# A change to a kernel

A Trainium2 kernel in raw Bass. Each change is traced through the code before it is run; then its result is given, and at the end why.

## The inputs

From the reference program:

~~~python
kernel_name = 'mk_decoder_preln_d4_seqx_r8_1fc3be'
~~~

The reference program's inputs, by name, type and shape:

~~~text
x: float32 [4, 256, 256]
ctx_1024: float32 [4, 256, 128]
fside_BxS2xS2_0: float32 [4, 256, 256]
fside_BxSx2_0: float32 [4, 256, 2]
L0_attn_norm_w: float32 [256]
L0_attn_in_proj_w: float32 [6448, 256]
L0_attn_conv_w: float32 [3072, 4]
L0_attn_conv_b: float32 [3072]
L0_attn_dt_bias: float32 [48]
L0_attn_A_log: float32 [48]
L0_attn_D_param: float32 [48]
L0_attn_inner_norm_w: float32 [3072]
L0_attn_out_proj_w: float32 [256, 3072]
L0_attn_conv_state: float32 [1, 3072, 3]
L0_attn_ssm_state: float32 [1, 48, 128, 64]
L0_xattn_Wq: float32 [128, 128]
L0_xattn_bq: float32 [128]
L0_xattn_Wk: float32 [128, 128]
L0_xattn_bk: float32 [128]
L0_ffn_gate_w: float32 [256, 64]
L0_ffn_gate_proj: float32 [64, 256, 96]
L0_ffn_up_proj: float32 [64, 256, 96]
L0_ffn_down_proj: float32 [64, 96, 256]
L1_attn_Wq: float32 [256, 256]
L1_attn_bq: float32 [256]
L1_attn_Wk: float32 [256, 256]
L1_attn_bk: float32 [256]
L1_attn_Wv: float32 [256, 256]
L1_attn_bv: float32 [256]
L1_attn_Wo: float32 [256, 256]
L1_attn_bo: float32 [256]
L1_xattn_in_proj_w: float32 [256, 128]
L1_xattn_conv_w: float32 [256, 4]
L1_xattn_conv_b: float32 [256]
L1_xattn_x_proj_w: float32 [40, 256]
L1_xattn_dt_proj_w: float32 [256, 8]
L1_xattn_dt_proj_b: float32 [256]
L1_xattn_A_log: float32 [256, 16]
L1_xattn_D: float32 [256]
L1_ffn_weight: float32 [256, 256]
L1_ffn_bias: float32 [256]
L2_attn_Wq: float32 [256, 256]
L2_attn_Wk: float32 [64, 256]
L2_attn_Wv: float32 [64, 256]
L2_attn_Wo: float32 [256, 256]
L2_ffn_w_r: float32 [256]
L2_ffn_b_r: float32 []
L2_ffn_w1: float32 [256, 1024]
L2_ffn_b1: float32 [1024]
L2_ffn_w2: float32 [1024, 256]
L2_ffn_b2: float32 [256]
L3_attn_W_in: float32 [8224, 256]
L3_attn_W_out: float32 [256, 2048]
L3_attn_gamma: float32 [2048]
L3_attn_beta: float32 [2048]
L3_attn_D: float32 [32, 64]
L3_xattn_Wq: float32 [256, 256]
L3_xattn_Wkv: float32 [128, 512]
L3_xattn_Wout: float32 [256, 256]
L3_xattn_bout: float32 [256]
L3_ffn_wg: float32 [256, 8]
L3_ffn_w1: float32 [8, 128, 256]
L3_ffn_w2: float32 [8, 256, 128]
~~~

## The kernel

This version passes the check below. Parts that the changes do not touch are left out, as marked.

~~~python
from contextlib import ExitStack
import numpy as np
import concourse.bass as bass
from concourse import mybir
F32 = mybir.dt.float32
BF16 = mybir.dt.bfloat16
ALU = mybir.AluOpType
ACT = mybir.ActivationFunctionType
AX = mybir.AxisListType.X
P = 128
B = 4
S = 256
D = 256
KT = D // P
ST = S // P
NT = B * ST
CTX = 128
# ... lines 18 to 24 left out
class Stage:
    def __init__(self, nc, name):
        self.nc, self.name, self.stack, self.sems = nc, name, ExitStack(), []
# ... lines 28 to 34 left out
    def sbuf(self, name, shape, dtype=F32):
        return self.stack.enter_context(self.nc.sbuf_tensor(f"{self.name}_{name}", shape, dtype))
    def psum(self, name, shape, dtype=F32):
        return self.stack.enter_context(self.nc.psum_tensor(f"{self.name}_{name}", shape, dtype))
# ... lines 39 to 49 left out
    def link(instruction):
        count[0] += 1
        instruction.then_inc(sem, 1)
        engine.wait_ge(sem, count[0])
        return instruction
# ... lines 55 to 60 left out
def normalize(nc, g, loads=(), rms=False, early=None):
# ... lines 62 to 70 left out
        v_chain, var_ready, a_chain, rstd_ready, xn_ready, transposed, copied, added = st.sem(
            "v_chain", "var_ready", "a_chain", "rstd_ready", "xn_ready", "transposed", "copied", "added")
# ... lines 73 to 156 left out
def mamba2(nc, g):
    res, xT, ident, identb, maskT = g["res"], g["xT"], g["ident"], g["identb"], g["maskT"]
    I = g["in"]
    with Stage(nc, "l0w") as wst:
        w_in = wst.sbuf("w_in", [P, KT, 2 * L0_I + 2 * L0_N + L0_H])
        w_out = wst.sbuf("w_out", [P, L0_J, D])
        h0 = wst.sbuf("h0", [P, L0_I])
        chan = wst.sbuf("chan", [P, L0_J, 10])
        heads = wst.sbuf("heads", [L0_H, 2])
# ... lines 166 to 172 left out
            exp_done = st.sem("exp_done")
# ... lines 174 to 506 left out
def row3(rows, h, groups, n=3):
    at = 32 * (h % groups)
    return rows[at:at + n, h // groups, :]
def log_decays(nc, outs, rowsL, rowsR, heads, groups, identb, maskT, last_rows=()):
# ... lines 511 to 518 left out
        last = nc.tensor.matmul(out.rearrange("p (n c) -> p n c", c=P)[:, 0:3:2, :], identb[:, :],
                                maskT[:, None, :].broadcast_to([P, 2, P]), start=False, stop=True)
    return last
def context_mix(nc, g):
    res, xT, I = g["res"], g["xT"], g["in"]
    with Stage(nc, "l0xw") as wst:
        w = wst.sbuf("w", [CTX, 2, CTX])
        bias = wst.sbuf("bias", [CTX, 2])
        normalize(nc, g, [(w[:, :, :], I["l0x_w"]), (bias[:, :], I["l0x_b"]), (g["ctxT"][:, :, :], I["ctxT"])])
        with Stage(nc, "l0x") as st:
# ... lines 529 to 539 left out
            with st.block() as block:
# ... lines 541 to 576 left out
                def _(act):
                    for b in range(B + 1):
# ... lines 579 to 591 left out
                        if b < B:
# ... lines 593 to 595 left out
                            for n in range(KT):
                                nc.scalar.activation(att[:, b % 2, n, :], pE[:, b % 2, n, :], ACT.Exp,
                                                     bias=small[:, b % 2, 0, n:n + 1],
                                                     accum_out=small[:, b % 2, 1, n:n + 1]).then_inc(att_done, 1)
                @block.vector
                def _(dve):
                    link = in_order(dve, v_chain)
                    for b in range(B + 1):
# ... lines 604 to 612 left out
                        if b >= 1:
                            dve.wait_ge(mixed, b)
                            now = res4(res)[:, b - 1, :, :]
# ... lines 616 to 618 left out
def mixture(nc, g):
    res, xT, I = g["res"], g["xT"], g["in"]
    TOK = B * S
    with Stage(nc, "moe") as wst:
# ... lines 623 to 626 left out
        with Stage(nc, "moer") as st:
# ... lines 628 to 633 left out
            loaded, logits, v_chain, shifted, exp_done = st.sem("loaded", "logits", "v_chain", "shifted", "exp_done")
# ... lines 635 to 680 left out
        with nc.Fori(0, MOE_E // MOE_UNROLL) as turn, Stage(nc, "moee") as st:
            R, U = MOE_RING, MOE_UNROLL
            LAG = 3
# ... lines 684 to 704 left out
            (cast, wt_ready, g_done, u_done, g_read, u_read, exp_done, one_plus, ln_done, inv_done, gated, h_done,
             o_done, o_act, o_dve, used) = st.sem(
                "cast", "wt_ready", "g_done", "u_done", "g_read", "u_read", "exp_done", "one_plus", "ln_done",
                "inv_done", "gated", "h_done", "o_done", "o_act", "o_dve", "used")
            with st.block() as block:
# ... lines 710 to 764 left out
                def _(act):
                    nc.scalar.preload_act_table_set(EXP_LN)
                    for e in range(U + LAG):
                        if e < U:
# ... lines 769 to 774 left out
                            nc.scalar.activation(ex[:, e % 4, :], gb[:, e % 4, :], ACT.Exp,
                                                 scale=-1.0).then_inc(exp_done, 1)
                        if e >= LAG:
                            i = e - LAG
                            act.wait_ge(o_done, i + 1)
                            if i >= 2:
                                act.wait_ge(used, i - 1)
# ... lines 782 to 784 left out
                        if 1 <= e <= U:
# ... lines 786 to 791 left out
                            nc.scalar.activation(ex[:, i % 4, :], lx[:, i % 2, :], ACT.Exp,
                                                 scale=-1.0).then_inc(inv_done, 1)
                @block.vector
                def _(dve):
                    dve.wait_ge(wt_ready, 1)
                    for e in range(U + LAG):
                        if e < U:
# ... lines 799 to 803 left out
                            dve.wait_ge(exp_done, e + 1)
                            nc.vector.tensor_scalar(ex[:, e % 4, :], ex[:, e % 4, :], 1.0, MOE_BIG, ALU.add,
                                                    ALU.min).then_inc(one_plus, 1)
                        if e >= LAG:
# ... lines 808 to 812 left out
                            for t in range(NT):
# ... lines 814 to 817 left out
                                if i >= 1 and t == 0:
                                    dve.wait_ge(used, i)
# ... lines 820 to 822 left out
                            last.then_inc(used, 1)
# ... lines 824 to 837 left out
TOK = B * S
HALF = TOK // 2
PAIRS = ((0, 0), (0, 1), (1, 0), (1, 1), (0, 2), (2, 0))
def split3(nc, link, c, r, parts):
    link(nc.vector.tensor_copy(parts[0], c))
    link(nc.vector.tensor_tensor(r, c, parts[0], ALU.subtract))
# ... lines 844 to 851 stand in the diff
        qf = st.sbuf("qf", [P, 2, HALF])
        t1 = st.sbuf("t1", [P, HALF])
        rest = st.sbuf("rest", [P, HALF])
        parts = st.sbuf("parts", [P, 2, 3, HALF], BF16)
# ... lines 856 to 858 left out
        proj, taken, qf_done, split_done, v_chain, v_proj, v_done = st.sem(
            "proj", "taken", "qf_done", "split_done", "v_chain", "v_proj", "v_done")
        sent = st.sem("sent0", "sent1")
        def srcs(src, k, cols):
            return src[:, k, cols] if src.shape[1] > 1 else src[:, 0, cols]
# ... lines 864 to 870 stand in the diff
                    for weight, ps in ((w, pm), (ws, pw)):
                        if weight is None:
                            continue
                        kts = weight.shape[1]
# ... lines 875 to 878 left out
                for t in range(NT):
                    if t >= 2:
                        pe.wait_ge(v_done, t - 1)
                    kts = vw.shape[1]
                    for k in range(kts):
                        last = nc.tensor.matmul(pv[:, t % 2, 0:heads * hd], srcs(vsrc, k, slice(t * P, (t + 1) * P)),
                                                vw[:, k, :], start=(k == 0), stop=(k == kts - 1))
# ... lines 886 to 893 stand in the diff
                            act.wait_ge(split_done, u - 1)
                        nc.scalar.activation(qf[0:width, u % 2, :], pm[0:width, u % 2, :], ACT.Identity,
                                             bias=0.0 if bias is None else bias).then_inc(taken, 1)
                if vb is None:
                    for t in range(NT):
                        act.wait_ge(v_proj, t + 1)
                        nc.scalar.copy(vaug[:, t, :, 0:hd], pv[:, t % 2, 0:heads * hd].rearrange(
                            "p (h d) -> p h d", d=hd)).then_inc(v_done, 1)
# ... lines 902 to 911 stand in the diff
                        dve.wait_ge(proj, u + 1)
                        def table(a):
                            if a.shape[1] == S:
                                return a[0:width, None, :].broadcast_to([width, HALF // S, S])
                            return a[0:width, half * HALF:(half + 1) * HALF].rearrange("p (b s) -> p b s", s=S)
                        def by_s(a):
                            return a.rearrange("p (b s) -> p b s", s=S)
                        link(nc.vector.tensor_tensor(by_s(t1[0:width, :]), by_s(pm[0:width, u % 2, :]),
                                                     table(tables[0]), ALU.mult))
                        nc.vector.tensor_tensor(by_s(now), by_s(pw[0:width, u % 2, :]),
                                                table(tables[1]), ALU.mult).then_inc(taken, 1)
                        dve.wait_ge(taken, u + 1)
                        link(nc.vector.tensor_tensor(now, now, t1[0:width, :], ALU.add))
# ... lines 925 to 931 stand in the diff
                    for t in range(NT):
                        dve.wait_ge(v_proj, t + 1)
                        nc.vector.tensor_tensor(
                            vaug[:, t, :, 0:hd], pv[:, t % 2, 0:heads * hd].rearrange("p (h d) -> p h d", d=hd),
# ... lines 936 to 962 stand in the diff
        mrest = st.sbuf("mrest", [H, S])
        mparts = st.sbuf("mparts", [H, 2, 3, S], BF16)
        ex = st.sbuf("ex", [P, XR, ST, S])
        quad = st.sbuf("quad", [P, 2, S])
# ... lines 967 to 969 left out
        pA = st.psum("pA", [P, 2, 2, S])
        pS = st.psum("pS", [P, 2, ST, S])
        pV = st.psum("pV", [P, 2, 512])
        pX = st.psum("pX", [P, 512])
        pE = st.psum("pE", [P, 512])
# ... lines 975 to 983 stand in the diff
            return P if causal and t == 0 else S
        def quad_at(j, lag):
            q = (j - lag) // 4
            return q if (j - lag) % 4 == 0 and 0 <= q < B * NQ else None
        def batch_at(j, lag):
            u = (j - lag) // H
            return u if (j - lag) % H == 0 and 0 <= u < B else None
        with st.block() as block:
            @block.sync
            def _(sp):
                def load_stacks(u, *stacks, part=slice(0, 1), of=1):
# ... lines 995 to 1016 stand in the diff
                for u in range(B):
                    if u >= 2:
                        pool.wait_ge(used, (u - 1) * NQ)
                    nc.gpsimd.tensor_copy(vb[:, u % 2, :, :, 0:HD + 1], vaug[:, u * ST:(u + 1) * ST, :, :]
                                          ).then_inc(v_in, 1)
            @block.tensor
            def _(pe):
                def first_scores(at):
                    u, n = at // H, at % H
                    t, pair = n // (H // 2), n % (H // 2)
                    if n == 0:
                        pe.wait_ge(q_in[u], 16 * (6 if u < RING else 12))
                        pe.wait_ge(k_in[u], 16 * (7 if u < RING else 12))
                    if at >= 2:
# ... lines 1031 to 1038 stand in the diff
                    last.then_inc(scored, 1)
                def shifted_scores(at):
                    u, h = at // H, at % H
                    if h == 0:
                        pe.wait_ge(m_rows[u], 16 * 3)
                    if at >= 2:
                        pe.wait_ge(exp_done, at - 1)
# ... lines 1046 to 1052 left out
                    last.then_inc(scored2, 1)
                def outputs(at):
                    u, q = at // NQ, at % NQ
                    if q == 0:
                        pe.wait_ge(v_in, u + 1)
                    pe.wait_ge(exp_done, 4 * (at + 1))
                    if at >= 2:
                        pe.wait_ge(quad_copied, at - 1)
# ... lines 1061 to 1066 left out
                    last.then_inc(used, 1)
                def turn_quad(at):
                    pe.wait_ge(quad_copied, at + 1)
# ... lines 1070 to 1074 left out
                    last.then_inc(quad_turned, 1)
                def turn_max(u):
                    pe.wait_ge(maxed, (u + 1) * H)
                    if u >= 2:
                        pe.wait_ge(added, u - 1)
                    for t in range(ST):
                        last = nc.tensor.transpose(pE[0:H, t * P:(t + 1) * P], negm[:, u % 2, t, :], ident[:, :])
# ... lines 1082 to 1088 stand in the diff
                                                       o[:, u % 2, t, k * P:(k + 1) * P], ident[:, :])
                    last.then_inc(turned, 1)
                def project(u):
                    pe.wait_ge(oT_done, u + 1)
                    for t in range(ST):
# ... lines 1094 to 1097 left out
                for i in STEPS:
# ... lines 1099 to 1108 left out
                        turn_max(batch_at(i, H + MAX_AT))
                    if batch_at(j, O_AT) is not None:
                        turn_o(batch_at(j, O_AT))
                    if batch_at(j, PROJ_AT) is not None:
                        project(batch_at(j, PROJ_AT))
# ... lines 1114 to 1121 stand in the diff
                        act.wait_ge(scored2, at + 1)
                        if at >= XR and at % 4 == 0:
                            act.wait_ge(used, (at - XR) // 4 + 1)
                        if causal:
                            nc.scalar.activation(ex[:, at % XR, 0, :], pS[:, at % 2, 0, :], ACT.Exp, scale=scale)
                            nc.scalar.activation(ex[:, at % XR, 1, P:S], pS[:, at % 2, 1, P:S], ACT.Exp,
                                                 scale=scale).then_inc(exp_done, 1)
                        else:
                            nc.scalar.activation(ex[:, at % XR, :, :], pS[:, at % 2, :, :], ACT.Exp,
                                                 scale=scale).then_inc(exp_done, 1)
                    q = quad_at(at, OUT_AT + 1)
                    if q is not None:
                        act.wait_ge(used, q + 1)
# ... lines 1135 to 1140 stand in the diff
                        if u >= 1:
                            act.wait_ge(outp, u)
                        nc.scalar.copy(oT[:, :, :], pE[:, :].rearrange("p (k q) -> p k q", k=KT)).then_inc(oT_done, 1)
            @block.vector
            def _(dve):
                link = in_order(dve, v_chain)
                def maximum(at):
                    u, n = at // H, at % H
                    t, pair = n // (H // 2), n % (H // 2)
                    dve.wait_ge(scored, at + 1)
                    nc.vector.tensor_reduce(negm[:, u % 2, t, 2 * pair:2 * pair + 2], pA[:, at % 2, :, 0:keys(t)],
                                            AX, ALU.max, negate=True).then_inc(maxed, 1)
                def normalized(at):
                    u, q = at // NQ, at % NQ
                    dve.wait_ge(quad_turned, at + 1)
                    heads = pX[:, 0:ST * P].rearrange("p (t h d) -> p t h d", t=ST, h=4)
                    link(nc.vector.reciprocal(rden[:, at % 2, :, :], heads[:, :, :, HD]))
                    for t in range(ST):
                        last = nc.vector.tensor_tensor(
# ... lines 1160 to 1172 stand in the diff
                        now = res4(res)[:, u, t, :]
                        proj = pE[:, t * D:(t + 1) * D]
                        if b_out is None:
                            last = nc.vector.tensor_tensor(now, now, proj, ALU.add)
                        else:
                            link(nc.vector.tensor_tensor(o[:, u % 2, t, :], b_out[:, :], proj, ALU.add))
                            last = nc.vector.tensor_tensor(now, now, o[:, u % 2, t, :], ALU.add)
                    last.then_inc(added, 1)
                for i in STEPS:
                    j = i - LAG
                    if i < N:
# ... lines 1184 to 1191 stand in the diff
    I, xT = g["in"], g["xT"]
    H, HD = 16, 16
    src = xT[:, :, :, :].rearrange("p k b s -> p k (b s)")
    with Stage(nc, "l1") as st:
        w = st.sbuf("w", [P, KT, 4, D])
        bias = st.sbuf("bias", [P, 2, KT])
# ... lines 1198 to 1208 stand in the diff
    KD = NKV * HD
# ... lines 1210 to 1227 stand in the diff
    src = xT[:, :, :, :].rearrange("p k b s -> p k (b s)")
    csrc = g["ctxT"][:, :, :].rearrange("p (k b) s -> p k (b s)", k=1)
    with Stage(nc, "l3x") as st:
        w = st.sbuf("w", [P, KT, 3, D])
        wk = st.sbuf("wk", [P, 1, 3, D])
# ... lines 1233 to 1249 stand in the diff
PI_C = float(np.float32(TWO_PI - PI_A - PI_B))
ROUND = 12582912.0
def axial_tables(nc, g, rope):
    I = g["in"]
    with Stage(nc, "axial") as st:
        pos = st.sbuf("pos", [P, TOK])
        meta = st.sbuf("meta", [P, 2])
        ang = st.sbuf("ang", [P, TOK])
        turns = st.sbuf("turns", [P, TOK])
        loaded, v_chain, ready, sine = st.sem("loaded", "v_chain", "ready", "sine")
        with st.block() as block:
            @block.sync
            def _(sp):
                sp.dma_start(pos[:, :], I["l3x_pos"]).then_inc(loaded, 16)
                sp.dma_start(meta[:, :], I["l3x_meta"]).then_inc(loaded, 16)
# ... lines 1265 to 1286 left out
            def _(act):
                for n in range(2):
                    act.wait_ge(ready, n + 1)
                    nc.scalar.activation(rope[:, n, :], rope[:, n, :], ACT.Sin).then_inc(sine, 1)
# ... lines 1291 to 1293 left out
def mamba1(nc, g):
    res, xn, I = g["res"], g["xn"], g["in"]
    with Stage(nc, "m1w") as wst:
# ... lines 1297 to 1303 left out
        with Stage(nc, "m1p") as st:
            exp_done = st.sem("exp_done")
            with st.block() as block:
                @block.scalar
                def _(act):
                    nc.scalar.activation(a[:, :, :], a[:, :, :], ACT.Exp).then_inc(exp_done, 1)
                @block.vector
                def _(dve):
                    dve.wait_ge(exp_done, 1)
# ... lines 1313 to 1317 left out
        with Stage(nc, "m1a") as st:
# ... lines 1319 to 1324 left out
            (proj, zeroed, raw_done, conv_done, v_chain, gate_sig, sig_done, u_done, xd_proj, xd_done, dt_proj, a_chain,
             soft_done, sent) = st.sem("proj", "zeroed", "raw_done", "conv_done", "v_chain", "gate_sig", "sig_done",
                                       "u_done", "xd_proj", "xd_done", "dt_proj", "a_chain", "soft_done", "sent")
            with st.block() as block:
# ... lines 1329 to 1353 left out
                def _(act):
# ... lines 1355 to 1367 left out
                    for n in range(M1_ET):
                        act.wait_ge(dt_proj, n + 1)
                        nc.scalar.activation(soft[:, 0, n, :], px[:, n, :, :].rearrange("p a s -> p (a s)"),
                                             ACT.Identity, bias=chan[:, n, 5:6]).then_inc(a_chain, 1)
# ... lines 1372 to 1374 left out
                        nc.scalar.activation(soft[:, 2, n, :], soft[:, 1, n, :], ACT.Exp,
                                             scale=-1.0).then_inc(a_chain, 1)
                        act.wait_ge(a_chain, 3 * n + 3)
                        nc.scalar.activation(soft[:, 3, n, :], soft[:, 2, n, :], ACT.Ln,
                                             bias=1.0).then_inc(soft_done, 1)
# ... lines 1380 to 1413 left out
        with Stage(nc, "m1b") as st:
            CH, NCH, R = M1_CH, M1_N // M1_CH, 3
# ... lines 1416 to 1427 left out
            units = [(b, n, c) for b in range(B) for n in range(M1_ET) for c in range(NCH)]
            READ_AT, TURN_AT, ADD_AT = 1, 2, 4
            with st.block() as block:
# ... lines 1431 to 1459 left out
                def _(dve):
# ... lines 1461 to 1471 left out
                    def add(b):
                        dve.wait_ge(turned, b + 1)
                        now = res4(res)[:, b, :, :]
# ... lines 1475 to 1514 left out
    res, xT, I = g["res"], g["xT"], g["in"]
    with Stage(nc, "l1fw") as wst:
        w = wst.sbuf("w", [P, KT, D])
        bias = wst.sbuf("bias", [P, D])
# ... lines 1519 to 1571 left out
    res, xT, I = g["res"], g["xT"], g["in"]
# ... lines 1573 to 1579 left out
        before = wst.sbuf("before", [P, ST, S])
# ... lines 1581 to 1672 left out
    res, xT, I = g["res"], g["xT"], g["in"]
# ... lines 1674 to 1782 left out
        rows = st.sbuf("rows", [P, 3, G4])
# ... lines 1784 to 1791 left out
        tiles = pt[:, :].rearrange("p (n c) -> p n c", n=G4)
        po = pt[:, 0:G * ST * O].rearrange("p (n c) -> p n c", c=O)
        (v_chain, ratio, a_chain, guess, scaled, turned, q_done, q_turned, qT_done, wbc_done, wrow_ps, wrow_done,
         outp, stepped) = st.sem("v_chain", "ratio", "a_chain", "guess", "scaled", "turned", "q_done", "q_turned",
# ... lines 1796 to 1890 left out
    res, xT, I = g["res"], g["xT"], g["in"]
# ... lines 1892 to 1935 left out
def mamba3(nc, g, before=None):
    I = g["in"]
    with Stage(nc, "l3w") as wst:
        w_in = wst.sbuf("w_in", [P, KT, 4 * L3_I + L3_H])
        w_out = wst.sbuf("w_out", [P, L3_J, D + 1])
# ... lines 1941 to 1945 left out
        rows = [(rowsL[:, :, :], I["ones_rows"][0:38]), (rowsR[:, :, :], I["ones_rows"][0:38])]
        if before is None:
            normalize(nc, g, weights + rows)
        else:
            early = nc.alloc_semaphore("l3_early", num=SEM_EARLY)
# ... lines 1951 to 1964 left out
def mamba3_heads(nc, g, name, m):
# ... lines 1966 to 1970 left out
    with Stage(nc, name) as st:
# ... lines 1972 to 1983 left out
        py = st.psum("py", [P, 512])
# ... lines 1985 to 1989 left out
        with st.block() as block:
# ... lines 1991 to 2042 left out
            def _(act):
                for j in range(L3_J):
# ... lines 2045 to 2056 left out
                    nc.scalar.activation(sig[:, j % 2, :], pz[:, 0:S], ACT.Tanh,
                                         scale=0.5).then_inc(sig_done, 1)
# ... lines 2059 to 2061 left out
                    nc.scalar.activation(xd[:, j % 2, :], ptr[:, 0:S], ACT.Copy,
                                         scale=chan[:, j, 0:1]).then_inc(xd_done, 1)
# ... lines 2064 to 2070 left out
            def _(dve):
                for j in range(L3_J + 2):
                    if j < L3_J:
# ... lines 2074 to 2079 left out
                        dve.wait_ge(exp_done, j + 1)
# ... lines 2081 to 2105 left out
def mamba3_ends(nc, g, name, m, end, start):
    res, xT = g["res"], g["xT"]
    w_in, w_out, gw, rowsL, rowsR = m["w_in"], m["w_out"], m["gw"], m["rowsL"], m["rowsR"]
    xin, xtok, yz, squares = m["xin"], m["xtok"], m["yz"], m["squares"]
    XC, ZC, BC, CC, AC = L3_COLS
    NQ = L3_I // 512
    with Stage(nc, name) as st:
# ... lines 2113 to 2127 left out
        with st.block() as block:
# ... lines 2129 to 2133 left out
            def _(pe):
# ... lines 2135 to 2140 left out
                if end is not None:
                    for t in range(ST):
# ... lines 2143 to 2146 left out
                        nc.tensor.matmul(pq[:, t, 0:1], squares[:, cols], g["ones"][:, 0:1],
                                         start=True, stop=True).then_inc(used, 1)
# ... lines 2149 to 2164 left out
            def _(act):
# ... lines 2166 to 2168 left out
                if end is not None:
# ... lines 2170 to 2172 left out
                    nc.scalar.activation(small[:, 5, :], small[:, 4, :], ACT.Exp, scale=-0.5).then_inc(guess, 1)
# ... lines 2174 to 2179 left out
            def _(dve):
# ... lines 2181 to 2187 left out
                if end is not None:
                    dve.wait_ge(used, ST)
# ... lines 2190 to 2192 left out
                    nc.vector.tensor_tensor(small[:, 3, :], small[:, 1, :], small[:, 2, :],
                                            ALU.subtract).then_inc(var_ready, 1)
# ... lines 2195 to 2222 left out
            def _(sp):
                if start is not None:
                    sp.wait_ge(split_done, 1)
                    for q in range(L3_G):
                        for n in range(3):
                            at = 32 * q + n
                            of = slice(q, L3_H, L3_G)
                            sp.dma_start(rowsR[at:at + 1, :, :], cs[of, n, :]).then_inc(rows, 16)
                            sp.dma_start(rowsL[at + 3:at + 4, :, :], cs[of, 3 + n, :]).then_inc(rows, 16)
                    sp.wait_ge(rows, 16 * 6 * L3_G)
STAGES = {0: mamba2, 1: context_mix, 2: mixture, 3: causal_attention, 4: mamba1, 5: ternary, 6: rotary_attention,
          7: quant_experts, 8: half_tokens, 9: mamba3, 10: positional_cross, 11: top_experts}
def lay_out(inputs):
    bf16 = mybir.dt.np(BF16)
    v = {k: np.asarray(a) for k, a in inputs.items()}
    def tiles(a):
# ... lines 2239 to 2245 stand in the diff
        "identb": np.eye(P, dtype=np.float32).astype(bf16),
        "maskT": np.where(i[:, None] > i[None, :], NEG, 0.0).astype(bf16),
        "mask": np.where(i[:, None] < i[None, :], NEG, 0.0).astype(bf16),
        "ones_rows": np.ones((70, HQ, S), bf16),
# ... lines 2250 to 2257 left out
        "ctxT": np.ascontiguousarray(v["ctx_1024"].transpose(2, 0, 1)),
        "l0x_w": np.stack([v["L0_xattn_Wq"].T, v["L0_xattn_Wk"].T], axis=1),
        "l0x_b": np.stack([v["L0_xattn_bq"], v["L0_xattn_bk"]], axis=1),
        "moe_gate": tiles(v["L0_ffn_gate_w"]),
        "moe_up": np.ascontiguousarray(np.concatenate([v["L0_ffn_gate_proj"], v["L0_ffn_up_proj"]], axis=2)
# ... lines 2263 to 2289 stand in the diff
    o["m1_chan"] = tiles(np.concatenate([v["L1_xattn_conv_w"], v["L1_xattn_conv_b"][:, None],
                                         v["L1_xattn_dt_proj_b"][:, None], v["L1_xattn_D"][:, None]], axis=1))
    o["m1_a_log"] = tiles(v["L1_xattn_A_log"])
    o["l1f_w"] = tiles(v["L1_ffn_weight"])
# ... lines 2294 to 2320 left out
def build(nc, I, out, stages=range(12)):
    ctx = ExitStack()
    g = {"in": I}
    def sbuf(name, shape, dtype=F32):
        return ctx.enter_context(nc.sbuf_tensor(name, shape, dtype))
    with ctx:
        g["bc_rows"] = nc.dram_tensor("bc_rows", (2 * M1_N, B * S), F32, kind="Internal").ap()
        g["score_row"] = nc.dram_tensor("score_row", (1, B * S), F32, kind="Internal").ap()
        g["parts"] = [nc.dram_tensor(f"parts_{n}", (3, D, B * S), BF16, kind="Internal").ap() for n in "qk"]
# ... lines 2330 to 2368 left out
def kernel(**inputs):
# ... lines 2370 to 2373 left out
    I = {name: nc.dram_tensor(f"in_{name}", a.shape, mybir.dt.from_np(a.dtype), kind="ExternalInput").ap()
# ... lines 2375 to 2379 left out
~~~

## The check

Each version is built for the chip and then run in the instruction-level simulator with its race detector on. The run must end, and the outputs must be finite and agree with the reference within bounds. A version can fail by a data race, a semaphore race, a deadlock, NaN or inf, wrong values, a read of memory that it has not written, or a refusal by the build. The simulator fills memory that was never written with NaN and refuses most reads of bytes that still belong to an earlier tile.

## Change 1, to the kernel above

~~~diff
--- before.py
+++ after.py
@@ -844,8 +844,14 @@
     link(nc.vector.tensor_copy(parts[1], r))
     link(nc.vector.tensor_tensor(r, r, parts[1], ALU.subtract))
     return nc.vector.tensor_copy(parts[2], r)
-def project_heads(nc, g, name, items, v, tables=None):
+def head_parts(parts, H, HD):
+    rows = min(P, H * HD)
+    tiles = H * HD // rows
+    flat = parts.rearrange("n w t -> n (w t)")[:, 0:H * HD * TOK]
+    return flat.rearrange("n (b f w t) -> n b f w t", b=B, f=tiles, w=rows)
+def project_heads(nc, g, name, items, v, stacks):
     units = [(item, half) for item in items for half in range(2)]
+    rotary = items[0][3] is not None
     vw, vb, vsrc, vaug = v
     heads, hd = vaug.shape[2], vaug.shape[3] - 1
     with Stage(nc, name) as st:
@@ -864,7 +870,7 @@
         with st.block() as block:
             @block.tensor
             def _(pe):
-                for u, ((w, ws, bias, src, out), half) in enumerate(units):
+                for u, ((w, ws, bias, tables, src, out), half) in enumerate(units):
                     cols = slice(half * HALF, (half + 1) * HALF)
                     if u >= 2:
                         pe.wait_ge(taken, u - 1)
@@ -886,8 +892,8 @@
                     last.then_inc(v_proj, 1)
             @block.scalar
             def _(act):
-                if tables is None:
-                    for u, ((w, ws, bias, src, out), half) in enumerate(units):
+                if not rotary:
+                    for u, ((w, ws, bias, tables, src, out), half) in enumerate(units):
                         width = w.shape[2]
                         act.wait_ge(proj, u + 1)
                         if u >= 2:
@@ -902,10 +908,12 @@
             @block.gpsimd
             def _(pool):
                 nc.gpsimd.memset(vaug[:, :, :, hd:hd + 1], 1.0)
+                for stack in stacks:
+                    nc.gpsimd.memset(stack[:, :, :, :].bitcast(F32), 0.0)
             @block.vector
             def _(dve):
                 link = in_order(dve, v_chain)
-                for u, ((w, ws, bias, src, out), half) in enumerate(units):
+                for u, ((w, ws, bias, tables, src, out), half) in enumerate(units):
                     width = w.shape[2]
                     now = qf[0:width, u % 2, :]
                     if tables is not None:
@@ -925,7 +933,7 @@
                     else:
                         dve.wait_ge(taken, u + 1)
                     if u >= 2:
-                        dve.wait_ge(sent[u % 2], 16 * (u // 2))
+                        dve.wait_ge(sent[u % 2], 32 * (u // 2))
                     split3(nc, link, now, rest[0:width, :],
                            [parts[0:width, u % 2, n, :] for n in range(3)]).then_inc(split_done, 1)
                 if vb is not None:
@@ -936,27 +944,31 @@
                             vb.rearrange("p (h d) -> p h d", d=hd), ALU.add).then_inc(v_done, 1)
             @block.sync
             def _(sp):
-                for u, ((w, ws, bias, src, out), half) in enumerate(units):
+                for u, ((w, ws, bias, tables, src, out), half) in enumerate(units):
                     width = w.shape[2]
                     sp.wait_ge(split_done, u + 1)
-                    sp.dma_start(out[:, :, half * HALF:(half + 1) * HALF].rearrange("n w t -> w n t"),
-                                 parts[0:width, u % 2, :, :]).then_inc(sent[u % 2], 16)
-                sp.wait_ge(sent[0], 16 * ((len(units) + 1) // 2))
-                sp.wait_ge(sent[1], 16 * (len(units) // 2))
-def attend(nc, g, name, H, HD, NKV, causal, scale, qparts, kparts, vaug, w_out, b_out):
+                    for e in range(2):
+                        sp.dma_start(out[:, 2 * half + e, :, :].rearrange("n w t -> w n t"),
+                                     parts[0:width, u % 2, :, e * S:(e + 1) * S]).then_inc(sent[u % 2], 16)
+                sp.wait_ge(sent[0], 32 * ((len(units) + 1) // 2))
+                sp.wait_ge(sent[1], 32 * (len(units) // 2))
+def head_stacks(st, H, NKV):
+    ring = B if H + NKV <= 40 else 3
+    return st.sbuf("qs", [P, ring, H, S], BF16), st.sbuf("ks", [P, ring, NKV, S], BF16)
+def attend(nc, g, name, H, HD, NKV, causal, scale, qparts, kparts, stacks, vaug, w_out, b_out):
     res, ident, identb = g["res"], g["ident"], g["identb"]
     R6 = 6 * HD
-    RING = B if H + NKV <= 40 else 3
+    qs, ks = stacks
+    RING = qs.shape[1]
+    KR = 96
     REP = H // NKV
     NQ = H // 4
     XR = 8
     N = B * H
-    LAG = H + 8
+    LAG = H + 10
     OUT_AT, TURN_AT, NORM_AT = 5, 8, 9
-    MAX_AT, O_AT, PROJ_AT, ADD_AT = 1, H + 6, H + 7, H + 8
+    MAX_AT, ROWS_AT, O_AT, PROJ_AT, ADD_AT = 1, 7, H + 6, H + 7, H + 8
     with Stage(nc, name) as st:
-        qs = st.sbuf("qs", [R6 + 3, RING, H, S], BF16)
-        ks = st.sbuf("ks", [R6 + 3, RING, NKV, S], BF16)
         vb = st.sbuf("vb", [P, 2, ST, NKV, 32])
         negm = st.sbuf("negm", [P, 2, ST, H])
         mT = st.sbuf("mT", [H, 2, S])
@@ -975,9 +987,9 @@
         k_in = st.sem(*[f"k_in{u}" for u in range(B)])
         q_in = st.sem(*[f"q_in{u}" for u in range(B)])
         m_rows = st.sem(*[f"m_rows{u}" for u in range(B)])
-        (v_in, scored, maxed, m_turned, v_chain, m_split, scored2, exp_done, used, quad_copied, quad_turned,
+        (v_in, scored, maxed, m_turned, m_taken, v_chain, m_split, scored2, exp_done, used, quad_copied, quad_turned,
          norm, turned, oT_done, outp, added) = st.sem(
-            "v_in", "scored", "maxed", "m_turned", "v_chain", "m_split", "scored2", "exp_done", "used",
+            "v_in", "scored", "maxed", "m_turned", "m_taken", "v_chain", "m_split", "scored2", "exp_done", "used",
             "quad_copied", "quad_turned", "norm", "turned", "oT_done", "outp", "added")
         STEPS = range(LAG + N + ADD_AT - H + 1)
         def keys(t):
@@ -995,22 +1007,19 @@
                     for c in range(len(PAIRS)):
                         rows = slice(c * HD, (c + 1) * HD)
                         for stack, parts, at, into in stacks:
-                            n = stack.shape[2] // of
-                            heads = slice(part.start * n, part.stop * n)
-                            sp.dma_start(stack[rows, u % RING, heads, :],
-                                         parts[PAIRS[c][at]].rearrange("(h d) (b t) -> b d h t", d=HD, b=B)[u, :, heads, :]
-                                         ).then_inc(into[u], 16)
+                            n, f = stack.shape[2] // of, parts.shape[2] // of
+                            tiles = slice(part.start * f, part.stop * f)
+                            sp.dma_start(
+                                stack[rows, u % RING, part.start * n:part.stop * n, :].rearrange(
+                                    "d (f h) t -> d f (h t)", f=f),
+                                parts[PAIRS[c][at], u, tiles, :, :].rearrange("f (d h) t -> d f (h t)", d=HD)
+                            ).then_inc(into[u], 16)
                 for u in range(RING):
                     load_stacks(u, (ks, kparts, 1, k_in), *(((qs, qparts, 0, q_in),) if u else ()))
-                    sp.dma_start(ks[R6:R6 + 3, u, :, :], g["in"]["ones_rows2"][:, 0:NKV, :]).then_inc(k_in[u], 16)
-                for u in range(B):
-                    sp.wait_ge(m_split, u + 1)
-                    for n in range(3):
-                        sp.dma_start(qs[R6 + n:R6 + n + 1, u % RING, :, :], mparts[:, u % 2, n, :]
-                                     ).then_inc(m_rows[u], 16)
-                    if RING < B and u < 2:
-                        sp.wait_ge(used, (u + 1) * NQ // 2)
-                        load_stacks(RING, (ks, kparts, 1, k_in), (qs, qparts, 0, q_in), part=slice(u, u + 1), of=2)
+                    sp.dma_start(ks[KR:KR + 3, u, :, :], g["in"]["ones_rows2"][:, 0:NKV, :]).then_inc(k_in[u], 16)
+                for u in range(2 if RING < B else 0):
+                    sp.wait_ge(used, (u + 1) * NQ // 2)
+                    load_stacks(RING, (ks, kparts, 1, k_in), (qs, qparts, 0, q_in), part=slice(u, u + 1), of=2)
             @block.gpsimd
             def _(pool):
                 nc.gpsimd.memset(vb[:, :, :, :, HD + 1:], 0.0)
@@ -1031,8 +1040,8 @@
                         pe.wait_ge(maxed, at - 1)
                     for e in range(2):
                         h = 2 * pair + e
-                        last = nc.tensor.matmul(pA[:, at % 2, e, 0:keys(t)], qs[0:R6, u % RING, h, t * P:(t + 1) * P],
-                                                ks[0:R6, u % RING, h // REP, 0:keys(t)], start=True, stop=not causal)
+                        last = nc.tensor.matmul(pA[:, at % 2, e, 0:keys(t)], qs[0:KR, u % RING, h, t * P:(t + 1) * P],
+                                                ks[0:KR, u % RING, h // REP, 0:keys(t)], start=True, stop=not causal)
                         if causal:
                             last = nc.tensor.matmul(pA[:, at % 2, e, t * P:(t + 1) * P], identb[:, :],
                                                     g["mask"][:, :], start=False, stop=True)
@@ -1082,7 +1091,7 @@
                     last.then_inc(m_turned, 1)
                 def turn_o(u):
                     pe.wait_ge(norm, (u + 1) * NQ)
-                    pe.wait_ge(m_split, min(u + 2, B))
+                    pe.wait_ge(m_taken, 5 * min(u + 1, B - 1) + 1)
                     for k in range(KT):
                         for t in range(ST):
                             last = nc.tensor.transpose(pE[:, k * S + t * P:k * S + (t + 1) * P],
@@ -1114,8 +1123,8 @@
             @block.scalar
             def _(act):
                 for c, (qa, ka) in enumerate(PAIRS):
-                    act.dma_start(qs[c * HD:(c + 1) * HD, 0, :, :],
-                                  qparts[qa].rearrange("(h d) (b t) -> b d h t", d=HD, b=B)[0]).then_inc(q_in[0], 16)
+                    act.dma_start(qs[c * HD:(c + 1) * HD, 0, :, :].rearrange("d (f h) t -> d f (h t)", f=qparts.shape[2]),
+                                  qparts[qa, 0, :, :, :].rearrange("f (d h) t -> d f (h t)", d=HD)).then_inc(q_in[0], 16)
                 for i in STEPS:
                     at = i - LAG
                     if 0 <= at < N:
@@ -1135,6 +1144,12 @@
                         if q >= 2:
                             act.wait_ge(quad_turned, q - 1)
                         nc.scalar.copy(quad[:, q % 2, :], pV[:, q % 2, 0:S]).then_inc(quad_copied, 1)
+                    u = batch_at(i, H + ROWS_AT)
+                    if u is not None:
+                        act.wait_ge(m_split, u + 1)
+                        for n in range(3):
+                            act.dma_start(qs[KR + n:KR + n + 1, u % RING, :, :], mparts[:, u % 2, n, :]
+                                          ).then_inc(m_rows[u], 16)
                     u = batch_at(at, O_AT)
                     if u is not None:
                         act.wait_ge(turned, u + 1)
@@ -1160,13 +1175,29 @@
                             o[:, u % 2, t, 4 * q * HD:4 * (q + 1) * HD].rearrange("p (h d) -> p h d", h=4),
                             heads[:, t, :, 0:HD], rden[:, at % 2, t, :, None].broadcast_to([P, 4, HD]), ALU.mult)
                     last.then_inc(norm, 1)
-                def split_max(u):
-                    dve.wait_ge(m_turned, u + 1)
-                    link(nc.vector.tensor_copy(mT[:, u % 2, :], pE[0:H, 0:S]))
-                    if u >= 2:
-                        dve.wait_ge(m_rows[u - 2], 16 * 3)
-                    split3(nc, link, mT[:, u % 2, :], mrest[:, :], [mparts[:, u % 2, i, :] for i in range(3)]
-                           ).then_inc(m_split, 1)
+                def split_max(u, step):
+                    now, parts = mT[:, u % 2, :], mparts[:, u % 2, :, :]
+                    if step == 0:
+                        dve.wait_ge(m_turned, u + 1)
+                        nc.vector.tensor_copy(now, pE[0:H, 0:S]).then_inc(m_taken, 1)
+                    elif step == 1:
+                        if u >= 2:
+                            dve.wait_ge(m_rows[u - 2], 16 * 3)
+                        dve.wait_ge(m_taken, 5 * u + 1)
+                        nc.vector.tensor_copy(parts[:, 0, :], now).then_inc(m_taken, 1)
+                    elif step == 2:
+                        dve.wait_ge(m_taken, 5 * u + 2)
+                        nc.vector.tensor_tensor(mrest[:, :], now, parts[:, 0, :], ALU.subtract).then_inc(m_taken, 1)
+                    elif step == 3:
+                        dve.wait_ge(m_taken, 5 * u + 3)
+                        nc.vector.tensor_copy(parts[:, 1, :], mrest[:, :]).then_inc(m_taken, 1)
+                    elif step == 4:
+                        dve.wait_ge(m_taken, 5 * u + 4)
+                        nc.vector.tensor_tensor(mrest[:, :], mrest[:, :], parts[:, 1, :], ALU.subtract
+                                                ).then_inc(m_taken, 1)
+                    else:
+                        dve.wait_ge(m_taken, 5 * u + 5)
+                        nc.vector.tensor_copy(parts[:, 2, :], mrest[:, :]).then_inc(m_split, 1)
                 def residual(u):
                     dve.wait_ge(outp, u + 1)
                     for t in range(ST):
@@ -1184,8 +1215,9 @@
                         maximum(i)
                     if quad_at(j, NORM_AT) is not None:
                         normalized(quad_at(j, NORM_AT))
-                    if batch_at(i, H + MAX_AT) is not None:
-                        split_max(batch_at(i, H + MAX_AT))
+                    for step in range(6):
+                        if batch_at(i, H + MAX_AT + step) is not None:
+                            split_max(batch_at(i, H + MAX_AT + step), step)
                     if batch_at(j, ADD_AT) is not None:
                         residual(batch_at(j, ADD_AT))
 def causal_attention(nc, g):
@@ -1198,11 +1230,12 @@
         rows = st.sbuf("rows", [P, 2, D])
         vaug = st.sbuf("vaug", [P, NT, H, HD + 1])
         normalize(nc, g, [(w[:, :, :, :], I["l1_w"]), (bias[:, :, :], I["l1_b"]), (rows[:, :, :], I["l1_rows"])])
-        parts = g["parts"]
-        items = [(w[:, :, n, f * P:(f + 1) * P], None, bias[:, n, f:f + 1], src, parts[n][:, f * P:(f + 1) * P, :])
+        stacks = head_stacks(st, H, H)
+        parts = [head_parts(g["parts"][n], H, HD) for n in range(2)]
+        items = [(w[:, :, n, f * P:(f + 1) * P], None, bias[:, n, f:f + 1], None, src, parts[n][:, :, f, :, :])
                  for n in range(2) for f in range(KT)]
-        project_heads(nc, g, "l1p", items, (w[:, :, 2, :], rows[:, 0, :], src, vaug))
-        attend(nc, g, "l1a", H, HD, H, True, HD ** -0.5, parts[0], parts[1], vaug, w[:, :, 3, :], rows[:, 1, :])
+        project_heads(nc, g, "l1p", items, (w[:, :, 2, :], rows[:, 0, :], src, vaug), stacks)
+        attend(nc, g, "l1a", H, HD, H, True, HD ** -0.5, parts[0], parts[1], stacks, vaug, w[:, :, 3, :], rows[:, 1, :])
 def rotary_attention(nc, g):
     I, xT = g["in"], g["xT"]
     H, HD, NKV = 32, 8, 8
@@ -1210,18 +1243,18 @@
     src = xT[:, :, :, :].rearrange("p k b s -> p k (b s)")
     with Stage(nc, "l2") as st:
         w = st.sbuf("w", [P, KT, 3 * D + 3 * KD])
-        rope = st.sbuf("rope", [P, 2, S])
+        rope = st.sbuf("rope", [P, 2, 2, S])
         vaug = st.sbuf("vaug", [P, NT, NKV, HD + 1])
-        normalize(nc, g, [(w[:, :, :], I["l2_w"]), (rope[:, :, :], I["l2_rope"])])
-        parts = g["parts"]
+        normalize(nc, g, [(w[:, :, :], I["l2_w"]), (rope[:, :, :, :], I["l2_rope"])])
+        stacks = head_stacks(st, H, NKV)
+        parts = [head_parts(g["parts"][0], H, HD), head_parts(g["parts"][1], NKV, HD)]
         k0 = 3 * D
-        items = [(w[:, :, f * P:(f + 1) * P], w[:, :, D + f * P:D + (f + 1) * P], None, src,
-                  parts[0][:, f * P:(f + 1) * P, :]) for f in range(KT)]
-        items.append((w[:, :, k0:k0 + KD], w[:, :, k0 + KD:k0 + 2 * KD], None, src, parts[1][:, 0:KD, :]))
-        project_heads(nc, g, "l2p", items, (w[:, :, k0 + 2 * KD:k0 + 3 * KD], None, src, vaug),
-                      tables=(rope[:, 0, :], rope[:, 1, :]))
-        attend(nc, g, "l2a", H, HD, NKV, False, HD ** -0.5, parts[0], parts[1][:, 0:KD, :], vaug,
-               w[:, :, 2 * D:3 * D], None)
+        items = [(w[:, :, f * P:(f + 1) * P], w[:, :, D + f * P:D + (f + 1) * P], None,
+                  (rope[:, 0, 0, :], rope[:, 0, 1, :]), src, parts[0][:, :, f, :, :]) for f in range(KT)]
+        items.append((w[:, :, k0:k0 + KD], w[:, :, k0 + KD:k0 + 2 * KD], None, (rope[:, 1, 0, :], rope[:, 1, 1, :]), src,
+                      parts[1][:, :, 0, :, :]))
+        project_heads(nc, g, "l2p", items, (w[:, :, k0 + 2 * KD:k0 + 3 * KD], None, src, vaug), stacks)
+        attend(nc, g, "l2a", H, HD, NKV, False, HD ** -0.5, parts[0], parts[1], stacks, vaug, w[:, :, 2 * D:3 * D], None)
 def positional_cross(nc, g):
     I, xT = g["in"], g["xT"]
     H, HD = 32, 8
@@ -1233,17 +1266,18 @@
         rows = st.sbuf("rows", [P, D])
         vaug = st.sbuf("vaug", [P, NT, H, HD + 1])
         normalize(nc, g, [(w[:, :, :, :], I["l3x_w"]), (wk[:, :, :, :], I["l3x_wk"]), (rows[:, :], I["l3x_row"])])
-        parts = g["parts"]
+        stacks = head_stacks(st, H, H)
+        parts = [head_parts(g["parts"][n], H, HD) for n in range(2)]
         with Stage(nc, "l3xr") as rt:
             rope = rt.sbuf("rope", [P, 2, TOK])
             axial_tables(nc, g, rope)
-            items = [(w[:, :, 0, f * P:(f + 1) * P], w[:, :, 1, f * P:(f + 1) * P], None, src,
-                      parts[0][:, f * P:(f + 1) * P, :]) for f in range(KT)]
-            items += [(wk[:, :, 0, f * P:(f + 1) * P], wk[:, :, 1, f * P:(f + 1) * P], None, csrc,
-                       parts[1][:, f * P:(f + 1) * P, :]) for f in range(KT)]
-            project_heads(nc, g, "l3xp", items, (wk[:, :, 2, :], None, csrc, vaug),
-                          tables=(rope[:, 0, :], rope[:, 1, :]))
-        attend(nc, g, "l3xa", H, HD, H, False, HD ** -0.5, parts[0], parts[1], vaug, w[:, :, 2, :], rows[:, :])
+            tables = (rope[:, 0, :], rope[:, 1, :])
+            items = [(w[:, :, 0, f * P:(f + 1) * P], w[:, :, 1, f * P:(f + 1) * P], None, tables, src,
+                      parts[0][:, :, f, :, :]) for f in range(KT)]
+            items += [(wk[:, :, 0, f * P:(f + 1) * P], wk[:, :, 1, f * P:(f + 1) * P], None, tables, csrc,
+                       parts[1][:, :, f, :, :]) for f in range(KT)]
+            project_heads(nc, g, "l3xp", items, (wk[:, :, 2, :], None, csrc, vaug), stacks)
+        attend(nc, g, "l3xa", H, HD, H, False, HD ** -0.5, parts[0], parts[1], stacks, vaug, w[:, :, 2, :], rows[:, :])
 TWO_PI = 6.283185307179586
 PI_A = 6.28125
 PI_B = float(np.float32(np.round((TWO_PI - PI_A) * 2 ** 21) / 2 ** 21))
@@ -2239,7 +2273,13 @@
         return np.ascontiguousarray(a.reshape(-1, P, *a.shape[1:]).swapaxes(0, 1))
     def col(a):
         return tiles(a)
+    def by_dim(heads, hd):
+        n = min(P // hd, heads)
+        at = np.arange(heads * hd).reshape(heads // n, n, hd)
+        return at.swapaxes(1, 2).reshape(-1)
     i = np.arange(P)
+    l1_at, l2_q, l2_k = by_dim(16, 16), by_dim(32, 8), by_dim(8, 8)
+    l1_order = {"q": l1_at, "k": l1_at, "v": np.arange(D), "o": np.arange(D)}
     o = {
         "x": np.ascontiguousarray(v["x"]),
         "ident": np.eye(P, dtype=np.float32),
@@ -2263,27 +2303,29 @@
                                        .reshape(MOE_E, KT, P, 2 * MOE_F).swapaxes(1, 2)),
         "moe_down": np.ascontiguousarray(v["L0_ffn_down_proj"]),
         "ones_rows2": np.ones((3, 32, S), bf16),
-        "l1_w": tiles(np.stack([v["L1_attn_W" + n].T for n in "qkvo"], axis=1)),
-        "l1_b": np.ascontiguousarray(np.stack([col(v["L1_attn_bq"]), col(v["L1_attn_bk"])], axis=1)),
+        "l1_w": tiles(np.stack([v["L1_attn_W" + n][l1_order[n]].T for n in "qkvo"], axis=1)),
+        "l1_b": np.ascontiguousarray(np.stack([col(v["L1_attn_bq"][l1_at]), col(v["L1_attn_bk"][l1_at])], axis=1)),
         "l1_rows": np.ascontiguousarray(np.broadcast_to(np.stack([v["L1_attn_bv"], v["L1_attn_bo"]]), (P, 2, D))),
     }
     swap = (np.arange(D) // 8) * 8 + (np.arange(D) + 4) % 8
     wq, wk = v["L2_attn_Wq"], v["L2_attn_Wk"]
-    o["l2_w"] = tiles(np.concatenate([wq, wq[swap], v["L2_attn_Wo"], wk, wk[swap[:64]], v["L2_attn_Wv"]]).T)
+    o["l2_w"] = tiles(np.concatenate([wq[l2_q], wq[swap][l2_q], v["L2_attn_Wo"], wk[l2_k], wk[swap[:64]][l2_k],
+                                      v["L2_attn_Wv"]]).T)
     inv = (1.0 / np.float32(10000.0) ** (np.arange(0, 4, dtype=np.float32) / np.float32(4))).astype(np.float32)
     ang = (np.arange(S, dtype=np.float32)[:, None] * inv[None, :]).astype(np.float32)
-    d = i % 8
+    d = np.stack([l2_q[i] % 8, l2_k[i % 64] % 8])
     o["l2_rope"] = np.ascontiguousarray(np.stack(
-        [np.cos(ang)[:, d % 4].T, np.sin(ang)[:, d % 4].T * np.where(d < 4, -1, 1)[:, None]], axis=1)
+        [np.cos(ang)[:, d % 4], np.sin(ang)[:, d % 4] * np.where(d < 4, -1, 1)]).transpose(3, 2, 0, 1)
     ).astype(np.float32)
     near = np.arange(D) ^ 1
     wq, (wk, wv) = v["L3_xattn_Wq"], np.split(v["L3_xattn_Wkv"], 2, axis=1)
-    o["l3x_w"] = tiles(np.stack([wq, wq[:, near], v["L3_xattn_Wout"]], axis=1))
-    o["l3x_wk"] = np.ascontiguousarray(np.stack([wk, wk[:, near], wv], axis=1))[:, None]
+    o["l3x_w"] = tiles(np.stack([wq[:, l2_q], wq[:, near][:, l2_q], v["L3_xattn_Wout"]], axis=1))
+    o["l3x_wk"] = np.ascontiguousarray(np.stack([wk[:, l2_q], wk[:, near][:, l2_q], wv], axis=1))[:, None]
     o["l3x_row"] = np.ascontiguousarray(np.broadcast_to(v["L3_xattn_bout"], (P, D)))
-    o["l3x_pos"] = np.ascontiguousarray(v["fside_BxSx2_0"].reshape(B * S, 2).T[(i % 8) // 4])
+    d = l2_q[i] % 8
+    o["l3x_pos"] = np.ascontiguousarray(v["fside_BxSx2_0"].reshape(B * S, 2).T[d // 4])
     freq = np.float32(10000.0) ** (-np.arange(2, dtype=np.float32) / np.float32(2))
-    o["l3x_meta"] = np.stack([freq[(i // 2) % 2], np.where(i % 2, 1.0, -1.0)], axis=1).astype(np.float32)
+    o["l3x_meta"] = np.stack([freq[(d // 2) % 2], np.where(d % 2, 1.0, -1.0)], axis=1).astype(np.float32)
     o["m1_w_in"] = np.ascontiguousarray(v["L1_xattn_in_proj_w"].T)
     o["m1_w_x"] = tiles(v["L1_xattn_x_proj_w"].T)
     o["m1_w_dt"] = np.ascontiguousarray(v["L1_xattn_dt_proj_w"].T)
~~~

### Trace

**Step 1. Inventory, in diff order.**
- `head_parts` views DRAM `parts` as n, b, f, w, t. `project_heads` takes `stacks`, and `tables` moves into each item.
- The unit tuples in the PE, Act, DVE and SP loops gain `tables`.
- Pool memsets both stacks as F32 zeros beside `vaug`.
- `sent` counts 32 per unit, with two DMAs per unit, one per batch.
- `head_stacks` allocates `qs`, `ks` on 128 partitions in the outer stage. `KR = 96`, and `LAG` goes from H + 8 to H + 10. `ROWS_AT = 7` is new.
- `m_taken` is added. SP loads use the new layout and SP no longer sends max rows.
- `first_scores` contracts 0:KR. `turn_o` waits on `m_taken`.
- Act loads `qs` batch 0 in the new layout and sends the max rows.
- `split_max` becomes six steps, spread over six trips.
- The three callers and the host weights, ropes and positions are permuted by `by_dim`.

**Step 2. DRAM layout.** L1 has H = 16, HD = 16, so rows = 128 and tiles = 2. `flat` holds 256·1024 elements, and t = 262144/(4·2·128) = 256. Unit half 1, e = 0 writes batch 2 from columns 0:256 of its 512, and that is the right batch. The load splits w as (d h) with d = 16, h = 8. `by_dim(16, 16)` puts channel f·128 + h·16 + d at row d·8 + h, so head f·8 + h lands in slot f·8 + h. For L2 k, rows = 64 and tiles = 1, and `by_dim(8, 8)` gives d·8 + h. The layouts agree.

**Step 3. Permuted tables.** L2 q uses `l2_q[i] % 8`, and row i of either tile holds the same d because the tiles differ by 128. L2 k has its own rope, read through `rope[0:width]` with width 64. `l3x_pos` and `l3x_meta` use the same d. V and output weights stay in head order. Values agree.

**Step 4. `sent`.** The first wait is at u = 2, `32 * 1`, after unit 0's two DMAs on `sent[0]`. The last L1 unit is 7, and the closing waits are 32·4 on each. Two DMAs share a semaphore, but each wait asks for their full sum, with no later DMA on it before the wait. Closed by `32 * (u // 2)`.

**Step 5. New rows.** With HD = 8, rows 48:96 of `qs` and `ks` are read by `first_scores`. Who writes them? The Pool memset covers all partitions and slots in the projection block, before the attend block. The operand of `shifted_scores` is left out, so its row range cannot be checked. The `k_in` counts remain 7 (six parts and the ones) or 12 for batch 3 in a ring of three, and `q_in` counts 6 or 12.

**Step 6. Space.** Stacks take 64 KiB in L1, 80 in L2 and 96 in L3x, the same bytes per partition `attend` took before. Projection adds about 14 KiB to that, less than `attend` holds through `ex` and `vb`, 16 KiB each at H = 32. No growth at the peak is visible.

**Step 7. `split_max` and max rows.** Steps 0 to 4 raise `m_taken` by five per batch, and step 5 raises `m_split`. For u = 0 the waits are 1, 2, 3, 4, 5, each one met by the preceding step; for u = 3 they are 16 to 20. In L1, batch 0 runs on DVE in trips 17 to 22, and Act sends rows in trip 16 + 7 = 23. `shifted_scores` of head 0 belongs to trip LAG = 26. The rewrite of `mparts` at u = 2 waits on `m_rows[0]` for 48, sent long before. For ring 3, batch 3's rows go to slot 0 in trip 135, when Act has already passed exp 92 through `scored2`, well beyond batch 0. That order holds.

**Step 8. `pE` after the larger LAG.** `pE` is shared by `turn_max`, `turn_o`, `project` and their readers. In L1, does `turn_max` still meet a satisfied `added`?
- `turn_max(u)` runs where `batch_at(i, H + MAX_AT)` is u: i = 17 + 16u, so 17, 33, 49, 65.
- With j = i − LAG, `turn_o(0)` runs at i = 26 + 22 = 48, `project(0)` at 26 + 23 = 49, and `residual(0)` at 26 + 24 = 50.
- Before the change LAG was 24: `turn_o(0)` 46, `project(0)` 47, `residual(0)` 48, all ahead of trip 49.

The PE definition of j is in lines left out. DVE prints `j = i - LAG`, and the PE loop uses the same name beside i.

**Step 9. Trip 49 on PE.** The body prints `turn_max(batch_at(i, H + MAX_AT))`, then `turn_o(...)`, then `project(batch_at(j, PROJ_AT))`. So `turn_max(2)` comes first, and for u >= 2 it executes `pe.wait_ge(added, u - 1)`, that is `added` >= 1. The only printed increment is `last.then_inc(added, 1)` in `residual`, and `residual(0)` begins with `dve.wait_ge(outp, u + 1)`, `outp` >= 1. `outp` comes from the projection matmuls; the incrementing line is left out, but Act also waits on it for `oT` reuse after projection. `project(0)` sits behind the blocked wait in the same PE stream. PE waits for DVE, and DVE waits for a later PE instruction.

**Step 10. Can anything break that cycle?** `turn_o(0)` at 48 needs `m_taken` >= 6, met by `split_max(1, 0)` in trip 33, so PE does reach trip 49. No other engine raises `added`, and the wait cannot be met on any schedule. With H = 32, `project(0)` is at 42 + 39 = 81 and `turn_max(2)` at 97, so L2 and L3x do not show it. L1 runs before those.

**Step 11. Weighing.** Layout, counts and new reads hold where printed. The certain fault is the circular wait in the L1 attention at trip 49: `turn_max(2)` on `added`, `residual(0)` on `outp`, `project(0)` behind `turn_max(2)`. The remaining doubt is the unprinted PE line for j. A deadlock is forecast.

Verdict before the run: it deadlocks (chance of passing: 4 in 100).

### Result

The version deadlocked.

~~~text
DeadlockException: Deadlock detected!
simulate(): machine quiescent with 43 timeline(s) still parked — deadlock:
  core 0 I-6192: parked on SemWait { wait: SyncWait { sync_type: semaphore, id: 131, ant_name: Some("l1a_used"), wait_mode: sem_ge_imm, wait_value: Some(8), wait_reg: None }, receive_overhead_ns: 35 }
  core 0 I-6650: parked on SemWait { wait: SyncWait { sync_type: semaphore, id: 138, ant_name: Some("l1a_added"), wait_mode: sem_ge_imm, wait_value: Some(1), wait_reg: None }, receive_overhead_ns: 29 }
  core 0 I-7234: parked on SemWait { wait: SyncWait { sync_type: semaphore, id: 129, ant_name: Some("l1a_scored2"), wait_mode: sem_ge_imm, wait
~~~

## Trying a fix

Step 9 found this fault. I-6650, parked on `l1a_added` >= 1, is `turn_max(2)` on PE. I-6192, `l1a_used` >= 8, is Pool's wait at u = 3. The `l1a_scored2` line is cut, likely Act. The repair can put `residual(0)` before trip 49; restoring `LAG` does so.

~~~diff
--- before.py
+++ after.py
@@ -966,5 +966,5 @@
     XR = 8
     N = B * H
-    LAG = H + 10
+    LAG = H + 8
     OUT_AT, TURN_AT, NORM_AT = 5, 8, 9
     MAX_AT, ROWS_AT, O_AT, PROJ_AT, ADD_AT = 1, 7, H + 6, H + 7, H + 8
~~~

With `LAG` 24 in L1, `project(0)` runs in trip 47 and `residual(0)` in 48, before `turn_max(2)` in 49; batch 1 ends in 64, before 65. The six split steps end in trip 22, Act sends rows in 23, and `shifted_scores` needs them in 24, so the order holds. No space or count changes. The main risk is a hidden fault in L2 or L3x, where the unprinted operand of `shifted_scores` must reach row 96. Chance of passing: 84 in 100.

The patched version passed the check.

The run confirms that the circular wait is gone in L1 and that L2 and L3x also end with values in bounds; the patched version was not run on a chip. It cures the fault by restoring the printed trip order. It gives up the two extra trips of lag for every head count, also at H = 32, where the cycle did not arise. The `l1a_scored2` reading was a guess, marked "likely", and the run does not test it.

## Why change 1 failed

The deciding rule comes from the code: a wait placed ahead of the instruction it depends on in one stream cannot be met. Before the change, `LAG = H + 8` protected these lines: it put `residual(0)` one trip ahead of the wait in `turn_max(2)`. On a chip (not run) the failing version would hang too: the Trainium skill's hang page lists unsatisfiable semaphore waits as a cause.

The trace in hindsight. The forecast was right, and by the real cause. Steps 8 and 9 decided it, and their trip numbers recount correctly. Step 6 has one false phrase: "`ex` and `vb`, 16 KiB each at H = 32". `vb` takes 512·NKV bytes per partition, so L2, with H = 32 and NKV = 8, has 4 KiB; only L3x has 16. It also leaves out L3x's `rope`, `[P, 2, TOK]` in F32, which holds 8 KiB more while that projection runs. That projection stays below `attend` still holds, since 16 + 4 exceeds 14 in L2 and 16 + 16 exceeds 14 + 8 in L3x. But "No growth at the peak is visible" misses L2's own `rope`: it goes from `[P, 2, S]` to `[P, 2, 2, S]`, from 2 to 4 KiB, and stays through `attend`, so the peak of L2 grows by 2 KiB. It stays below that of L3x, whose stacks, `ex` and `vb` take 128 KiB against 100 in L2. Steps 8 and 9 rested on the left-out PE line for j and on the left-out `outp` increment; the parked `l1a_added` >= 1 and the pass of the patched version support both readings. The trip given for head 0 of `shifted_scores`, 26 in step 7 and 24 in the fix, also rests on left-out lines of the PE loop. Step 5 left the operand of `shifted_scores` open. The failing run did not get past L1, and the patched version passed with that operand unchanged.

To carry over. When a pipeline lag grows, recompute for every head count the trip in which each ring-reuse wait stands and the trip of the instruction that frees it. Then follow what the freeing instruction itself waits for, and check in each engine's stream that nothing in that chain stands behind the wait; where two of them fall in one trip, the order within the trip decides.
